# A change to a kernel

A Trainium2 kernel in raw Bass. Each change is traced through the code before it is run; then its result is given, and at the end why.

## The inputs

The reference program's inputs, by name, type and shape:

~~~text
x: float32 [8, 512, 512]
ctx_1024: float32 [8, 120, 512]
mask_Bx1xSxS2_ik1: int32 [8, 1, 512, 120]
L0_xattn_wq: float32 [512, 512]
L0_xattn_bq: float32 [512]
L0_xattn_wk: float32 [512, 512]
L0_xattn_bk: float32 [512]
L0_xattn_wv: float32 [512, 512]
L0_xattn_bv: float32 [512]
L0_xattn_wo: float32 [512, 512]
L0_xattn_bo: float32 [512]
L0_ffn_w1: float32 [2048, 512]
L0_ffn_b1: float32 [2048]
L0_ffn_w2: float32 [512, 2048]
L0_ffn_b2: float32 [512]
~~~

## The kernel

This version passes the check below. Parts that the changes do not touch are left out, as marked.

~~~python
from contextlib import ExitStack
import concourse.bass as bass
from concourse import mybir
ALU = mybir.AluOpType
ACT = mybir.ActivationFunctionType
F32 = mybir.dt.float32
F32R = mybir.dt.float32r
BF16 = mybir.dt.bfloat16
I32 = mybir.dt.int32
U8 = mybir.dt.uint8
AX_X = mybir.AxisListType.X
P = 128
LN_EPS = 1e-5
RMS_EPS = 1e-5
QUANT_FLOOR = 1e-5
QMAX = 127.0
MASKED_SCORE = 1e-9
H_FLOOR = QUANT_FLOOR * RMS_EPS ** 0.5
Y_FLOOR = QUANT_FLOOR * (RMS_EPS * LN_EPS) ** 0.5
MAGIC = 12582912.0
def xattn_bitffn_kernel(nc, x, ctx_in, mask, wq, bq, wk, bk, wv, bv, wo, bo, w1, b1, w2, b2, out):
    NB, S, D = x.shape
    S2 = ctx_in.shape[1]
    F = w1.shape[0]
    HD = 32
    HG = P // HD
    G = D // P
    T = S // P
    KD = D // P
    KF = F // P
    U = G * T
    CH = 512
    FC = F // CH
    GK = HG * S2
    SCALE = float(HD) ** -0.5
    assert S == CH and D == CH and GK <= CH and T == G and FC == 4 and KF == 16
    NU = NB * U
    NT = NB * T
    LAG = 3
    UP0, GELU0, SQ0, ABS0, QH0, DOWN0, YOUT0 = 23, 26, 27, 28, 29, 31, 35
    XR = 7
# ... lines 42 to 49 stand in the diff
        if u == 15 and more:
            PT.append(("k", a + 1, 0))
        if n >= LAG:
            PT.append(("p", n - LAG, 0))
        if u == 7 and more:
            PT.append(("c", a + 1, 0))
        if u == 11 and more:
            PT.append(("x", a + 1, 0))
        if u == 12 and more:
            PT += [("x", a + 1, 1), ("x", a + 1, 2)]
        if u == 13 and more:
            PT.append(("x", a + 1, 3))
        if u == 0:
            AJ.append(("q", a, 1))
        if u == 1:
            AJ.append(("q", a, 2))
        if u == 3 and a > 0:
            AJ += [("o", a - 1, 3), ("w", a - 1, 0)]
        if u in (4, 5, 6) and a > 0:
            AJ.append(("w", a - 1, u - 3))
        if u in (7, 11, 15):
            AJ.append(("o", a, u // 4 - 1))
        if u == 8:
            AJ.append(("q", a, 3))
        if u == 9 and more:
            AJ.append(("k", a + 1, 0))
        if u == 10 and more:
            AJ.append(("v", a + 1, 0))
        if u == 14 and more:
            AJ.append(("q", a + 1, 0))
    PT += [("p", n, 0) for n in range(NU - LAG, NU)]
    AJ.append(("o", NB - 1, 3))
    PT_N = {use: i for i, use in enumerate(PT)}
    AJ_N = {use: i for i, use in enumerate(AJ)}
    PT_ACT = {use: i for i, use in enumerate(use for use in PT if use[0] != "k")}
    AJ_ACT = {use: i for i, use in enumerate(use for use in AJ if use[0] != "w")}
    with ExitStack() as stack:
# ... lines 87 to 92 left out
        ident = sb("ident", [P, P])
# ... lines 94 to 98 left out
        bo_row = sb("bo_row", [P, D])
        b1_row = sb("b1_row", [P, F])
        b2_row = sb("b2_row", [P, D])
        wq_h = sb("wq_h", [P, KD, D], F32R)
        wq_l = sb("wq_l", [P, KD, D], F32R)
        wo_h = sb("wo_h", [P, KD, D], F32R)
        wo_l = sb("wo_l", [P, KD, D], F32R)
        wk_s = sb("wk_s", [P, KD, D])
        wv_s = sb("wv_s", [P, KD, D])
        w1T = sb("w1T", [P, KD, F], BF16)
        w2T = sb("w2T", [P, KF, D], BF16)
        w_abs = sb("w_abs", [P, 2, 4])
        w_mean = sb("w_mean", [P, 2])
        w_inv = sb("w_inv", [P, 2])
        w_deq = sb("w_deq", [P, 2])
        xn = sb("xn", [P, T, D])
        xnT_h = sb("xnT_h", [P, KD, S], F32R)
        xnT_l = sb("xnT_l", [P, KD, S], F32R)
        ctx_k = sb("ctx_k", [P, D])
        ctx_s = ctx_k[0:S2]
        mask_in = ctx_k[:].bitcast(I32)[:, 0:T * S2].rearrange("p (t c) -> p t c", t=T)
        ctxT = sb("ctxT", [P, KD, S2])
        kblk = sb("kblk", [P, G, HG, S2])
        v_s = sb("v_s", [S2, 2, D])
# ... lines 123 to 133 left out
        ln1 = sb("ln1", [P, 3, T])
        x2 = sb("x2", [P, XR, D])
        yw = sb("yw", [P, 2, D])
# ... lines 137 to 139 left out
        y_deq = sb("y_deq", [P, 8])
        q_x = sb("q_x", [P, 2, D], BF16)
        q_xT = sb("q_xT", [P, 3, KD, P], BF16)
        hid = sb("hid", [P, 2, F])
        hs = sb("hs", [P, 7, T])
# ... lines 145 to 151 stand in the diff
        ps_t = [psum(f"ps_t{i}", [P, CH]) for i in range(2)]
        ps_a = psum("ps_a", [P, CH])
        ps_z = psum("ps_z", [P, CH])
# ... lines 155 to 161 stand in the diff
            pt_full pt_evac xT_low k_ready a_full a_evac oT_low
            sc_full sc_masked sc_max exp_done inv_ready prob_ready
# ... lines 164 to 169 stand in the diff
            if count > 0:
                eng.wait_ge(s[name], count)
        x_v = x.rearrange("b (t p) d -> b p t d", p=P)
        xt_v = x.rearrange("b (t p) d -> b t p d", p=P)
        mask_v = mask.rearrange("b o (t p) k -> (b o) p t k", p=P)
# ... lines 175 to 198 stand in the diff
                sp.dma_start(x2[:, k % XR], xt_v[b, t]).then_inc(s[f"res{k % XR}_in"], 16)
            def turn_x(k):
                wait(sp, "qx_ready", k + 1)
                wait(sp, "z_full", FC * (k - 2))
                sp.dma_start_transpose(q_xT[:, k % 3], q_x[:, k % 2]).then_inc(s[f"qxT{k % 3}_in"], 16)
            def turn_h(k):
                wait(sp, "qh_ready", k + 1)
                wait(sp, "y_full", k - 1)
                sp.dma_start_transpose(q_hT[:, k % 2], q_h[:]).then_inc(s[f"qhT{k % 2}_in"], 16)
            def store(k):
                b, t = divmod(k, T)
                wait(sp, "y_evac", k + 1)
                sp.dma_start(out_v[b, t], x2[:, k % XR]).then_inc(s[f"out{k % XR}"], 16)
            def slot(n):
                a, u = divmod(n, U)
                more = a + 1 < NB
                if u == 0:
                    if more:
                        wait(sp, "pt_full", PT_N[("k", a, 0)] + 1)
                        sp.dma_start(mask_in, mask_v[a + 1]).then_inc(s["mask_in"], 16)
# ... lines 219 to 221 left out
                    if more:
                        wait(sp, "hidden_ready", a + 2)
# ... lines 224 to 229 left out
                if u in (6, 7, 10, 11) and a > 0:
                    turn_x(T * (a - 1) + (6, 7, 10, 11).index(u))
                k = tile_at(n, YOUT0)
                if k is not None:
                    store(k)
                if u == 13 and a + 2 < NB:
                    wait(sp, "pt_full", PT_N[("x", a + 1, 3)] + 1)
# ... lines 237 to 276 stand in the diff
            sp.wait_ge(s["wT_full"], 4 * 6)
            for n in range(U, NU):
                slot(n)
            for k in range(28, 31):
                load_residual(k)
# ... lines 282 to 299 left out
        def _(pe):
            def pt_bank(use):
                i = PT_N[use]
                if i >= 2:
                    kind, a, k = PT[i - 2]
                    if kind == "x":
                        wait(pe, "xT_low", KD * a + k + 1)
                    elif kind == "k":
                        wait(pe, "k_ready", a + 1)
                    else:
                        wait(pe, "pt_evac", PT_ACT[PT[i - 2]] + 1)
                return ps_t[i % 2]
            def a_bank(use):
                i = AJ_N[use]
                if i >= 1:
                    kind, a, g = AJ[i - 1]
# ... lines 316 to 319 left out
                    else:
                        wait(pe, "a_evac", AJ_ACT[AJ[i - 1]] + 1)
                return ps_a
            def product3(bank, k, kinds):
                for i, (w, m) in enumerate(kinds):
                    last = nc.tensor.matmul(bank, w, m, start=(k == 0 and i == 0), stop=(k == KD - 1 and i == 2))
                return last
            def turn_xn(a, k):
                bank = pt_bank(("x", a, k))
                wait(pe, "xn_ready", T * (a + 1))
                for t in range(T):
                    last = nc.tensor.transpose(bank[:, t * P:(t + 1) * P], xn[:, t, k * P:(k + 1) * P], ident[:])
                last.then_inc(s["pt_full"], 1)
            def turn_ctx(a):
                bank = pt_bank(("c", a, 0))
                wait(pe, "ctx_in", 16 * (a + 1))
                for k in range(KD):
                    last = nc.tensor.transpose(bank[:, k * S2:(k + 1) * S2], ctx_s[:, k * P:(k + 1) * P],
                                               ident[0:S2, 0:S2])
                last.then_inc(s["pt_full"], 1)
            def turn_keys(a):
                bank = pt_bank(("k", a, 0))
                wait(pe, "a_evac", AJ_ACT[("k", a, 0)] + 1)
                for g in range(G):
                    last = nc.tensor.transpose(bank[:, g * S2:(g + 1) * S2], ctx_s[:, g * P:(g + 1) * P],
                                               ident[0:S2, 0:S2])
                last.then_inc(s["pt_full"], 1)
            def project_ctx(a, what, w):
                bank = a_bank((what, a, 0))
                wait(pe, "pt_evac", PT_ACT[("c", a, 0)] + 1)
                for k in range(KD):
                    last = nc.tensor.matmul(bank[0:S2, :], ctxT[:, k], w[:, k], start=(k == 0), stop=(k == KD - 1))
                last.then_inc(s["a_full"], 1)
            def project_q(a, g):
                bank = a_bank(("q", a, g))
                if g == 0:
                    wait(pe, "xT_low", KD * (a + 1))
                for k in range(KD):
                    wh, wl = wq_h[:, k, g * P:(g + 1) * P], wq_l[:, k, g * P:(g + 1) * P]
                    last = product3(bank[:], k, ((wh, xnT_h[:, k]), (wh, xnT_l[:, k]), (wl, xnT_h[:, k])))
                last.then_inc(s["a_full"], 1)
            def scores(n):
                a, u = divmod(n, U)
                g, t = divmod(u, T)
# ... lines 364 to 370 left out
            def turn_probs(n):
                bank = pt_bank(("p", n, 0))
                wait(pe, "prob_ready", n + 1)
                for i in range(HG):
                    last = nc.tensor.transpose(bank[0:S2, i * P:(i + 1) * P], prob[:, n % 4, i * S2:(i + 1) * S2],
                                               ident[:])
                last.then_inc(s["pt_full"], 1)
            def attend(a, g):
                bank = a_bank(("o", a, g))
# ... lines 380 to 382 left out
                for i in range(HG):
                    h = g * HG + i
                    last = nc.tensor.matmul(bank[i * HD:(i + 1) * HD, :], v_s[:, a % 2, h * HD:(h + 1) * HD],
                                            probT[0:S2, i], start=True, stop=True)
                last.then_inc(s["a_full"], 1)
            def project_out(a, t, bank):
                if t == 0:
                    wait(pe, "oT_low", G * (a + 1))
                if a == 0 and t == 0:
                    pe.wait_ge(s["wo_split"], 1)
                for k in range(KD):
                    oh, ol = oT_h[:, k, t * P:(t + 1) * P], oT_l[:, k, t * P:(t + 1) * P]
# ... lines 395 to 400 stand in the diff
                for i in range(KD):
                    last = nc.tensor.matmul(bank[:], q_xT[:, k % 3, i], w1T[:, i, c * CH:(c + 1) * CH],
                                            start=(i == 0), stop=(i == KD - 1))
                last.then_inc(s["z_full"], 1)
            def ffn_down(k, quarters):
                if quarters[0] == 0:
                    wait(pe, "y_evac", k)
                    wait(pe, f"qhT{k % 2}_in", 16 * (k // 2 + 1))
                for q in quarters:
                    for f in range(4 * q, 4 * q + 4):
                        last = nc.tensor.matmul(ps_y[:], q_hT[:, k % 2, f], w2T[:, f], start=(f == 0),
# ... lines 412 to 430 stand in the diff
                    else:
# ... lines 432 to 439 stand in the diff
                more = a + 1 < NB
                scores(n)
                if u == 15 and more:
                    turn_keys(a + 1)
                if u == 3 and a > 0:
                    attend(a - 1, 3)
                if u in (7, 11, 15):
                    attend(a, u // 4 - 1)
                if n >= LAG:
# ... lines 449 to 458 stand in the diff
                    turn_xn(a + 1, 0)
                if u == 12 and more:
                    turn_xn(a + 1, 1)
                if u == 13 and more:
                    turn_xn(a + 1, 3)
                if u == 0:
                    project_q(a, 1)
                if u == 1:
                    project_q(a, 2)
                if u == 8:
                    project_q(a, 3)
                if u == 14 and more:
                    project_q(a + 1, 0)
                if u == 9 and more:
                    project_ctx(a + 1, "k", wk_s)
# ... lines 474 to 476 left out
                    project_out(a - 1, u - 3, a_bank(("w", a - 1, u - 3)))
                if n >= DOWN0:
                    q = (n - DOWN0) % 4
                    ffn_down((n - DOWN0) // 4, (q,))
                if u == 3 and a > 0:
# ... lines 482 to 496 stand in the diff
                slot(n)
            turn_probs(NU - 3)
            ffn_up(26, 1, ps_z)
            ffn_down(24, (1,))
            turn_probs(NU - 2)
            ffn_up(26, 2, ps_z)
            ffn_down(24, (2,))
            turn_probs(NU - 1)
            ffn_up(26, 3, ps_z)
# ... lines 506 to 525 left out
        def _(act):
            def evac_xn(a, k):
                wait(act, "pt_full", PT_N[("x", a, k)] + 1)
                nc.scalar.copy(xnT_h[:, k], ps_t[PT_N[("x", a, k)] % 2][:]).then_inc(s["pt_evac"], 1)
            def evac_ctx(a):
                wait(act, "pt_full", PT_N[("c", a, 0)] + 1)
                nc.scalar.copy(ctxT[:], ps_t[PT_N[("c", a, 0)] % 2][:, 0:KD * S2].rearrange("p (k c) -> p k c", k=KD)
                               ).then_inc(s["pt_evac"], 1)
            def evac_probs(n):
                a, u = divmod(n, U)
                g, t = divmod(u, T)
                if t == 0 and n > 0:
                    wait(act, "a_full", AJ_N[("o", (n - 1) // U, (n - 1) % U // T)] + 1)
                wait(act, "pt_full", PT_N[("p", n, 0)] + 1)
                nc.scalar.copy(probT[0:S2, :, t * P:(t + 1) * P],
                               ps_t[PT_N[("p", n, 0)] % 2][0:S2, :].rearrange("p (h q) -> p h q", h=HG)
# ... lines 542 to 550 left out
            def evac_keys(a):
                wait(act, "a_full", AJ_N[("k", a, 0)] + 1)
                nc.scalar.copy(ctx_s, ps_a[0:S2, :]).then_inc(s["a_evac"], 1)
# ... lines 554 to 556 left out
            def exps(n):
                wait(act, "sc_max", n + 1)
                for i in range(HG):
                    last = nc.scalar.activation(prob[:, n % 4, i * S2:(i + 1) * S2],
                                                ps_s[n % 3][:, i * S2:(i + 1) * S2], ACT.Exp,
                                                bias=nmax[:, n % 4, i:i + 1], accum_out=psums[:, n % 4, i:i + 1])
                last.then_inc(s["exp_done"], 1)
            def gelu(k):
                wait(act, "z_evac", FC * (k + 1))
                nc.scalar.activation(hid[:, k % 2], hid[:, k % 2], ACT.Gelu).then_inc(s["gelu_done"], 1)
            def square_h(k):
                wait(act, "gelu_done", k + 1)
                if k > 0:
                    wait(act, f"qhT{(k - 1) % 2}_in", 16 * ((k - 1) // 2 + 1))
# ... lines 571 to 585 stand in the diff
                else:
                    dst = w2T[:, 4 * q:4 * q + 4, r * P:(r + 1) * P]
                    src = ps_z[:].rearrange("p (c d) -> p c d", c=4)
                nc.scalar.activation(dst, src, ACT.Copy, bias=-MAGIC).then_inc(s["wT_act"], 1)
            def slot(n):
                a, u = divmod(n, U)
# ... lines 592 to 594 left out
                if u in (7, 11, 15):
                    evac_o(a, u // 4 - 1)
                if n >= LAG:
                    evac_probs(n - LAG)
                exps(n)
# ... lines 600 to 610 stand in the diff
                    evac_xn(a + 1, 0)
                if u == 12 and more:
                    evac_xn(a + 1, 1)
                    evac_xn(a + 1, 2)
                if u == 13 and more:
# ... lines 616 to 623 left out
                if u == 8:
                    evac_q(a, 3)
                if u == 14 and more:
                    evac_q(a + 1, 0)
                if u == 9 and more:
# ... lines 629 to 648 stand in the diff
                slot(n)
            for n in range(NU - LAG, NU):
                evac_probs(n)
            evac_o(NB - 1, 3)
            for k in range(26, NT):
# ... lines 654 to 656 left out
        def _(dve):
            v = nc.vector
            def xT_low(a, k):
                wait(dve, "pt_evac", PT_ACT[("x", a, k)] + 1)
                v.tensor_tensor(xnT_l[:, k], ps_t[PT_N[("x", a, k)] % 2][:], xnT_h[:, k].bitcast(F32), ALU.subtract
                                ).then_inc(s["xT_low"], 1)
            def oT_low(a, g):
                wait(dve, "a_evac", AJ_ACT[("o", a, g)] + 1)
                v.scalar_tensor_tensor(oT_l[:, g], ps_a[:], bv_col[:, g:g + 1], oT_h[:, g].bitcast(F32),
                                       ALU.add, ALU.subtract).then_inc(s["oT_low"], 1)
            def ln1_stats(a, t):
                wait(dve, "x_in", 16 * (a + 1))
                v.bn_stats(out=bn1[:, t], in_=xn[:, t]).then_inc(s["ln1_part"], 1)
                wait(dve, "ln1_part", T * a + t + 1)
                v.bn_aggr(out=mv1[:, t], in_=bn1[:, t]).then_inc(s["ln1_stats"], 1)
            def hide(a, src):
                wait(dve, "mask_in", 16 * (a + 1))
                v.tensor_scalar(hidden_key[:, a % 2], src, 0.0, None, ALU.is_equal).then_inc(s["hidden_ready"], 1)
            def spread_keys(a):
                wait(dve, "pt_full", PT_N[("k", a, 0)] + 1)
                bank = ps_t[PT_N[("k", a, 0)] % 2]
                for i in range(HG):
                    r = slice(i * HD, (i + 1) * HD)
                    last = v.tensor_tensor(kblk[r, :, i], bank[r, 0:G * S2].rearrange("p (g c) -> p g c", g=G),
                                           bk_col[r].unsqueeze(2).to_broadcast([HD, G, S2]), ALU.add)
                last.then_inc(s["k_ready"], 1)
            def softmax_max(n):
                a, u = divmod(n, U)
                sc = ps_s[n % 3][:, 0:GK].rearrange("p (h c) -> p h c", h=HG)
                if u == 0:
                    wait(dve, "hidden_ready", a + 1)
# ... lines 688 to 691 left out
                v.tensor_reduce(out=nmax[:, n % 4], in_=sc, op=ALU.max, axis=AX_X, negate=True
                                ).then_inc(s["sc_max"], 1)
            def invert_sums(n):
                wait(dve, "exp_done", n + 1)
                v.reciprocal(pinv[:, n % 4], psums[:, n % 4]).then_inc(s["inv_ready"], 1)
            def residual(k, bank):
                a, t = divmod(k, T)
                wait(dve, "xres_ready", k + 1)
                v.tensor_tensor(x2[:, k % XR], bank[:], x2[:, k % XR], ALU.add).then_inc(s["x2_ready"], 1)
            def wo_done(k):
                a, t = divmod(k, T)
                wait(dve, "a_full", AJ_N[("w", a, t)] + 1)
            def ln2_scales(k):
# ... lines 705 to 714 left out
                v.tensor_reduce(out=yq[:, 0, t:t + 1], in_=yw[:, k % 2], op=ALU.max, axis=AX_X,
                                apply_absolute_value=True).then_inc(s["y_abs"], 1)
                wait(dve, "y_abs", k + 1)
                v.tensor_scalar(yq[:, 1, t:t + 1], yq[:, 0, t:t + 1], Y_FLOOR, 1.0 / QMAX, ALU.max, ALU.mult
                                ).then_inc(s["y_scales"], 1)
                wait(dve, "y_scales", 2 * k + 1)
                v.reciprocal(yq[:, 2, t:t + 1], yq[:, 1, t:t + 1]).then_inc(s["y_scales"], 1)
            def evac_up(k, c, bank):
# ... lines 723 to 726 left out
                v.scalar_tensor_tensor(hid[:, k % 2, c * CH:(c + 1) * CH], bank[:], y_deq[:, k % 8:k % 8 + 1],
                                       b1_row[:, c * CH:(c + 1) * CH], ALU.mult, ALU.add).then_inc(s["z_evac"], 1)
            def h_scale(k):
                t = k % T
                wait(dve, "gelu_done", k + 1)
                v.tensor_reduce(out=hs[:, 3, t:t + 1], in_=hid[:, k % 2], op=ALU.max, axis=AX_X,
                                apply_absolute_value=True).then_inc(s["h_abs"], 1)
                wait(dve, "h_abs", k + 1)
                v.tensor_scalar(hs[:, 4, t:t + 1], hs[:, 3, t:t + 1], H_FLOOR, 1.0 / QMAX, ALU.max, ALU.mult
                                ).then_inc(s["h_scales"], 1)
                wait(dve, "h_scales", 2 * k + 1)
                v.reciprocal(hs[:, 5, t:t + 1], hs[:, 4, t:t + 1]).then_inc(s["h_scales"], 1)
            def evac_down(k):
                wait(dve, "x2b2_ready", k + 1)
                wait(dve, "hdeq_ready", k + 1)
# ... lines 742 to 775 stand in the diff
                else:
                    dst = w2T[:, 4 * q:4 * q + 4, r * P:(r + 1) * P]
                    src = ps_y[:].rearrange("p (c d) -> p c d", c=4)
                v.tensor_scalar(dst, src, -MAGIC, None, ALU.add).then_inc(s["wT_dve"], 1)
            def slot(n):
                a, u = divmod(n, U)
# ... lines 782 to 790 left out
                if u == 15 and more:
                    spread_keys(a + 1)
# ... lines 793 to 796 left out
                if u in (7, 11, 15):
                    oT_low(a, u // 4 - 1)
                if n >= UP0:
                    evac_up((n - UP0) // FC, (n - UP0) % FC, ps_z)
                if n == 0:
# ... lines 802 to 816 stand in the diff
                    ln2_scales(T * (a - 1) + u - 7)
                k = tile_at(n, ABS0)
                if k is not None:
                    h_scale(k)
                if u == 1 and more:
                    hide(a + 1, mask_in)
                if u in (1, 2) and more:
                    ln1_stats(a + 1, 2 * u - 2)
                    ln1_stats(a + 1, 2 * u - 1)
                if u == 11 and more:
                    xT_low(a + 1, 0)
                if u == 12 and more:
                    xT_low(a + 1, 1)
# ... lines 830 to 849 stand in the diff
                    dve.wait_ge(s["bias_in"], 48)
                slot(n)
            invert_sums(NU - 1)
            h_scale(25)
            for c in range(1, FC):
                evac_up(26, c, ps_z)
# ... lines 856 to 860 left out
            for t in range(2):
                dve.wait_ge(s["a_full"], len(AJ) + t + 1)
# ... lines 863 to 866 left out
            for t in range(2, 4):
                dve.wait_ge(s["a_full"], len(AJ) + t + 1)
# ... lines 869 to 873 left out
                evac_down(k - 2)
                h_scale(k)
            evac_down(NT - 2)
            evac_down(NT - 1)
# ... lines 878 to 891 stand in the diff
                wait(pool, f"res{k % XR}_in", 16 * (k // XR + 1))
                gp.tensor_tensor(x2[:, k % XR], x2[:, k % XR], bo_row[:], ALU.add).then_inc(s["xres_ready"], 1)
            def round_x(k):
                t = k % T
                wait(pool, "y_scales", 2 * k + 2)
                gp.tensor_scalar(yw[:, k % 2], yw[:, k % 2], yq[:, 2, t:t + 1], MAGIC, ALU.mult, ALU.add
                                 ).then_inc(s["y_magic"], 1)
                wait(pool, "y_magic", k + 1)
                if k >= 2:
                    wait(pool, f"qxT{(k - 2) % 3}_in", 16 * ((k - 2) // 3 + 1))
                gp.tensor_scalar(q_x[:, k % 2], yw[:, k % 2], 1.0, -MAGIC, ALU.mult, ALU.add
                                 ).then_inc(s["qx_ready"], 1)
            def y_factor(k):
                t = k % T
                wait(pool, "ln2_stats", k + 1)
                gp.tensor_scalar(yq[:, 3, t:t + 1], mv2[:, t, 1:2], 1.0 + RMS_EPS, RMS_EPS * LN_EPS, ALU.mult, ALU.add
# ... lines 908 to 912 left out
                gp.tensor_tensor(yq[:, 5, t:t + 1], yq[:, 4, t:t + 1], yq[:, 0, t:t + 1], ALU.mult
                                 ).then_inc(s["y_math"], 1)
                wait(pool, "y_math", 3 * k + 3)
                gp.tensor_scalar(y_deq[:, k % 8:k % 8 + 1], yq[:, 5, t:t + 1], QUANT_FLOOR, w_deq[:, 0:1], ALU.max,
                                 ALU.mult).then_inc(s["ydeq_ready"], 1)
            def add_b2(k):
                wait(pool, "y_sub", k + 1)
                gp.tensor_tensor(x2[:, k % XR], x2[:, k % XR], b2_row[:], ALU.add).then_inc(s["x2b2_ready"], 1)
            def normalize(n):
                wait(pool, "inv_ready", n + 1)
                pr = prob[:, n % 4].rearrange("p (h c) -> p h c", h=HG)
                gp.tensor_tensor(pr, pr, pinv[:, n % 4].unsqueeze(2).to_broadcast([P, HG, S2]), ALU.mult
                                 ).then_inc(s["prob_ready"], 1)
            def round_h(k):
# ... lines 927 to 929 left out
                gp.tensor_scalar(hid[:, k % 2], hid[:, k % 2], hs[:, 5, t:t + 1], MAGIC, ALU.mult, ALU.add
                                 ).then_inc(s["h_magic"], 1)
                wait(pool, "h_magic", k + 1)
                gp.tensor_scalar(q_h[:], hid[:, k % 2], 1.0, -MAGIC, ALU.mult, ALU.add).then_inc(s["qh_ready"], 1)
            def h_factor(k):
                t = k % T
                gp.tensor_scalar(hs[:, 1, t:t + 1], hs[:, 0, t:t + 1], 1.0 / F, RMS_EPS, ALU.mult, ALU.add
# ... lines 937 to 940 left out
                wait(pool, "h_rms", 3 * k + 2)
                gp.tensor_tensor(hs[:, 6, t:t + 1], hs[:, 3, t:t + 1], hs[:, 2, t:t + 1], ALU.mult
                                 ).then_inc(s["h_rms"], 1)
                wait(pool, "h_rms", 3 * k + 3)
# ... lines 945 to 954 stand in the diff
                gp.tensor_scalar(piece, piece, MAGIC + 1.0, MAGIC - 1.0, ALU.min, ALU.max
                                 ).then_inc(s["w_ready_pool"], 1)
            def slot(n):
                a, u = divmod(n, U)
# ... lines 959 to 967 left out
                k = tile_at(n, QH0)
                if k is not None:
                    round_h(k)
                if n > 0:
# ... lines 972 to 979 stand in the diff
                    add_b2(T * (a - 1) + u - 8)
                if u == 2 and a > 0:
# ... lines 982 to 988 stand in the diff
            pool.wait_ge(s["consts_pool"], 1)
            gp.affine_select(out=ident[:], in_=ident[:], compare_op=ALU.not_equal, fill=1.0, base=0,
                             pattern=[[-1, P]], channel_multiplier=1).then_inc(s["consts_pool"], 1)
# ... lines 992 to 998 stand in the diff
                slot(n)
            normalize(NU - 1)
            round_h(25)
            h_factor(25)
# ... lines 1003 to 1039 left out
~~~

## The check

Each version is built for the chip and then run in the instruction-level simulator with its race detector on. The run must end, and the outputs must be finite and agree with the reference within bounds. A version can fail by a data race, a semaphore race, a deadlock, NaN or inf, wrong values, a read of memory that it has not written, or a refusal by the build. The simulator fills memory that was never written with NaN and refuses most reads of bytes that still belong to an earlier tile. The race detector takes semaphore waits and drains, with what follows from them, as order. Queue order serves between TensorE's matmuls and transposes, except in the row-tile case below; on another engine it does not order a compute instruction's write after an earlier compute instruction's read, whatever the distance. It also counts as data races, when nothing orders them, two engines on one PSUM bank and 32-partition quadrant, reads included; two matmuls from different row tiles of one tiling mode into one bank and quadrant; and two Pool instructions in which different Q7 cores both read or both write the same 16 partitions, the cores being counted from each operand's start partition. A wait on an engine's compute instruction covers its earlier compute instructions. Most reads of SBUF or PSUM bytes last written under another tensor's name are refused, padding included.

## Change 1, to the kernel above

~~~diff
--- before.py
+++ after.py
@@ -42,8 +42,8 @@
     def tile_at(n, first):
         k, r = divmod(n - first, FC)
         return k if r == 0 and 0 <= k < NT else None
-    PT = [("x", 0, k) for k in range(KD)] + [("c", 0, 0), ("k", 0, 0)]
-    AJ = [("q", 0, 0), ("k", 0, 0), ("v", 0, 0)]
+    PT = [("c", 0, 0), ("k", 0, 0)] + [("x", 0, k) for k in range(KD)]
+    AJ = [("k", 0, 0), ("q", 0, 0), ("v", 0, 0)]
     for n in range(NU):
         a, u = divmod(n, U)
         more = a + 1 < NB
@@ -145,7 +145,7 @@
         h_deq = sb("h_deq", [P, T])
         q_h = sb("q_h", [P, F], BF16)
         q_hT = sb("q_hT", [P, 2, KF, P], BF16)
-        ones = q_hT[:, 0, 0:2].rearrange("p k q -> p (k q)").bitcast(F32)
+        ones = q_xT[:, 0, 0:2].rearrange("p k q -> p (k q)").bitcast(F32)
         mask0_in = yw[:].rearrange("p a d -> p (a d)").bitcast(I32)[:, 0:T * S2].rearrange("p (t c) -> p t c", t=T)
         stage = x2[:, 0:T].rearrange("p t d -> p (t d)")
         ps_s = [psum(f"ps_s{i}", [P, CH]) for i in range(3)]
@@ -155,7 +155,7 @@
         ps_y = psum("ps_y", [P, CH])
         z_tail = (ps_z, ps_s[0], ps_s[1])
         wo_tail = (ps_s[2], ps_t[0], ps_t[1], ps_a)
-        names = """wq_in wk_in wv_in wo_in piece0_in piece1_in piece2_in wq_high wq_split wo_high wo_split bias_in
+        names = """wq_in wk_in wv_in wo_in wq_high wq_split wo_high wo_split bias_in
             bias_col_in x_in ctx_in mask_in consts_pool consts_dve bias_ready kblk_zero
             abs_act abs_dve w_sum w_stats w_round_dve w_round_pool w_ready_dve w_ready_pool wT_full wT_act wT_dve
             ln1_part ln1_stats ln1_math xn_ready hidden_ready
@@ -164,6 +164,7 @@
             xres_ready x2_ready ln2_part ln2_stats y_sub y_abs y_scales y_magic qx_ready y_math ydeq_ready x2b2_ready
             z_full z_evac gelu_done sq_done h_abs h_scales h_magic qh_ready h_rms hdeq_ready y_full y_evac""".split()
         names += [f"res{i}_in" for i in range(XR)] + [f"out{i}" for i in range(XR)]
+        names += [f"piece{p}_in" for p in range(8)]
         names += [f"qxT{i}_in" for i in range(3)] + [f"qhT{i}_in" for i in range(2)]
         s = {n: sem(n) for n in names}
         def wait(eng, name, count):
@@ -175,24 +176,26 @@
         out_v = out.rearrange("b (t p) d -> b t p d", p=P)
         w1_v = w1.rearrange("(j c p) d -> j p c d", p=P, c=KF // 4)
         w2_v = w2.rearrange("(j p) f -> j p f", p=P)
-        PIECE_BUF = (0, 1, 0, 1, 2, 0, 1, 2)
-        piece_bufs = (hid[:, 0], hid[:, 1], stage)
-        SECOND = (5, 6, 7, 0, 1, 2, 3, 4)
-        SECOND_BUF = (0, 1, 2, 0, 1, 2, 0, 1)
-        SECOND_LOADS = (3, 3, 2, 4, 4, 3, 5, 5)
-        WROUND, WTURN = 8, 9
-        def dve_rounds(j):
-            return j % 2 == 0
+        raw2 = [w2T[:, 8 * i:8 * i + 8].rearrange("p k d -> p (k d)").bitcast(F32) for i in range(2)]
+        raw_h = q_hT[:].rearrange("p a k q -> p (a k q)").bitcast(F32)
+        piece_buf = (hid[:, 0], hid[:, 1], raw2[0], raw2[1], raw_h, stage, hid[:, 0], hid[:, 1])
+        TURN = (0, 1, 2, 3, 6, 5, 7, 4)
+        ROUND_AT = (3, 3, 4, 5, 11, 11, 12, 13)
+        TURN_AT = (4, 5, 6, 7, 12, 13, 14, 15)
+        SUM_ACT_AT = {1: 2, 3: 4, 7: 6}
+        SUM_DVE_AT = {1: 3, 5: 5, 8: 7}
+        TOTAL_AT = {2: 0, 9: 1}
+        SCALES_AT = {2: 0, 10: 1}
         block = stack.enter_context(nc.Block())
         @block.sync
         def _(sp):
-            def load_piece(p, buf):
+            def load_piece(p):
                 m, j = divmod(p, 4)
                 if m == 0:
-                    dst, src = piece_bufs[buf].rearrange("p (c d) -> p c d", d=D), w1_v[j]
+                    dst, src = piece_buf[p].rearrange("p (c d) -> p c d", d=D), w1_v[j]
                 else:
-                    dst, src = piece_bufs[buf], w2_v[j]
-                sp.dma_start(dst, src).then_inc(s[f"piece{buf}_in"], 16)
+                    dst, src = piece_buf[p], w2_v[j]
+                sp.dma_start(dst, src).then_inc(s[f"piece{p}_in"], 16)
             def load_residual(k):
                 b, t = divmod(k, T)
                 wait(sp, f"out{k % XR}", 16 * (k // XR))
@@ -237,40 +240,31 @@
                     sp.dma_start(xn[:], x_v[a + 2]).then_inc(s["x_in"], 16)
             sp.dma_start(xn[:], x_v[0]).then_inc(s["x_in"], 16)
             sp.dma_start(ctx_s, ctx_in[0]).then_inc(s["ctx_in"], 16)
+            sp.dma_start(wk_s[:], wk.rearrange("(k p) n -> p k n", p=P)).then_inc(s["wk_in"], 16)
             sp.dma_start(stage.rearrange("p (k n) -> p k n", k=KD), wq.rearrange("(k p) n -> p k n", p=P)
                          ).then_inc(s["wq_in"], 16)
-            sp.dma_start(wk_s[:], wk.rearrange("(k p) n -> p k n", p=P)).then_inc(s["wk_in"], 16)
             sp.dma_start(mask0_in, mask_v[0]).then_inc(s["mask_in"], 16)
             sp.dma_start(wv_s[:], wv.rearrange("(k p) n -> p k n", p=P)).then_inc(s["wv_in"], 16)
-            load_piece(0, 0)
-            load_piece(1, 1)
+            for p in range(4):
+                load_piece(p)
+            wait(sp, "pt_full", PT_N[("k", 0, 0)] + 1)
+            sp.dma_start(mask_in, mask_v[1]).then_inc(s["mask_in"], 16)
             sp.wait_ge(s["wq_split"], 1)
             sp.dma_start(stage.rearrange("p (k n) -> p k n", k=KD), wo.rearrange("(k p) n -> p k n", p=P)
                          ).then_inc(s["wo_in"], 16)
             wait(sp, "pt_full", PT_N[("x", 0, 3)] + 1)
             sp.dma_start(xn[:], x_v[1]).then_inc(s["x_in"], 16)
-            sp.wait_ge(s["abs_act"], 1)
-            load_piece(2, 0)
-            sp.wait_ge(s["abs_dve"], 1)
-            load_piece(3, 1)
+            load_piece(4)
             sp.wait_ge(s["wo_split"], 1)
-            load_piece(4, 2)
-            wait(sp, "pt_full", PT_N[("k", 0, 0)] + 1)
-            sp.dma_start(mask_in, mask_v[1]).then_inc(s["mask_in"], 16)
-            sp.wait_ge(s["abs_act"], 2)
-            load_piece(5, 0)
+            load_piece(5)
             wait(sp, "hidden_ready", 2)
             sp.dma_start(ctx_s, ctx_in[1]).then_inc(s["ctx_in"], 16)
-            sp.wait_ge(s["abs_dve"], 2)
-            load_piece(6, 1)
-            sp.wait_ge(s["abs_act"], 3)
-            load_piece(7, 2)
             for v, dst in ((bo, bo_row), (b1, b1_row), (b2, b2_row)):
                 sp.dma_start(dst[:], v.rearrange("(a d) -> a d", a=1).to_broadcast([P, v.shape[0]])
                              ).then_inc(s["bias_in"], 16)
-            for j in range(3, 8):
-                sp.wait_ge(s["wT_full"], 4 * (j - 2))
-                load_piece(SECOND[j], SECOND_BUF[j])
+            for j in range(2):
+                sp.wait_ge(s["wT_full"], 4 * (j + 1))
+                load_piece(6 + j)
             if NB > 2:
                 wait(sp, "pt_full", PT_N[("x", 1, 3)] + 1)
                 sp.dma_start(xn[:], x_v[2]).then_inc(s["x_in"], 16)
@@ -395,6 +389,9 @@
                     last = product3(bank[:], k, ((oh, wo_h[:, k]), (oh, wo_l[:, k]), (ol, wo_h[:, k])))
                 last.then_inc(s["a_full"], 1)
             def ffn_up(k, c, bank, uses_ago=1):
+                if k == 0 and c == 0:
+                    pe.wait_ge(s["wT_act"], 16)
+                    pe.wait_ge(s["wT_dve"], 16)
                 wait(pe, "z_evac", FC * k + c + 1 - uses_ago)
                 if c == 0:
                     wait(pe, f"qxT{k % 3}_in", 16 * (k // 3 + 1))
@@ -412,19 +409,18 @@
                                                 stop=(f == KF - 1))
                 if quarters[-1] == 3:
                     last.then_inc(s["y_full"], 1)
-            def sum_weights():
-                pe.wait_ge(s["abs_act"], 4)
-                pe.wait_ge(s["abs_dve"], 4)
-                nc.tensor.matmul(ps_z[:, 0:8], ones, w_abs[:].rearrange("p m j -> p (m j)"), start=True, stop=True
-                                 ).then_inc(s["w_sum"], 1)
-            def turn_piece(j):
-                m = SECOND[j] // 4
-                piece = piece_bufs[SECOND_BUF[j]]
-                if dve_rounds(j):
+            def total_weights(m):
+                pe.wait_ge(s["abs_act"], 2 * (m + 1))
+                pe.wait_ge(s["abs_dve"], 2 * (m + 1))
+                wait(pe, "wT_act", 8 * m)
+                nc.tensor.matmul(ps_z[:, 0:4], ones, w_abs[:, m], start=True, stop=True).then_inc(s["w_sum"], 1)
+            def turn_piece(j, quarters):
+                p = TURN[j]
+                if j % 2 == 0:
                     pe.wait_ge(s["w_ready_dve"], j // 2 + 1)
                 else:
                     pe.wait_ge(s["w_ready_pool"], j // 2 + 1)
-                for q in range(4):
+                for q in quarters:
                     if q % 2 == 0:
                         wait(pe, "wT_act", 2 * j + q // 2)
                         bank = ps_z
@@ -432,8 +428,8 @@
                         wait(pe, "wT_dve", 2 * j + q // 2)
                         bank = ps_y
                     for c in range(4):
-                        col = c * D + q * P if m == 0 else (4 * q + c) * P
-                        last = nc.tensor.transpose(bank[:, c * P:(c + 1) * P], piece[:, col:col + P], ident[:])
+                        col = c * D + q * P if p < 4 else (4 * q + c) * P
+                        last = nc.tensor.transpose(bank[:, c * P:(c + 1) * P], piece_buf[p][:, col:col + P], ident[:])
                     last.then_inc(s["wT_full"], 1)
             def slot(n):
                 a, u = divmod(n, U)
@@ -449,10 +445,8 @@
                     turn_probs(n - LAG)
                 if n >= UP0:
                     ffn_up((n - UP0) // FC, (n - UP0) % FC, ps_z)
-                if n == 7:
-                    sum_weights()
-                if WTURN <= n < WTURN + 8:
-                    turn_piece(n - WTURN)
+                if n in TURN_AT:
+                    turn_piece(TURN_AT.index(n), (0, 1))
                 if u == 7 and more:
                     turn_ctx(a + 1)
                 if u == 11 and more:
@@ -482,15 +476,19 @@
                     project_out(a - 1, 0, a_bank(("w", a - 1, 0)))
                 if u == 12 and more:
                     turn_xn(a + 1, 2)
+                if n in TURN_AT:
+                    turn_piece(TURN_AT.index(n), (2, 3))
+                if n in TOTAL_AT:
+                    total_weights(TOTAL_AT[n])
             pe.wait_ge(s["consts_pool"], 2)
-            for k in range(KD):
-                turn_xn(0, k)
             turn_ctx(0)
-            pe.wait_ge(s["wq_split"], 1)
-            project_q(0, 0)
             pe.wait_ge(s["wk_in"], 16)
             project_ctx(0, "k", wk_s)
             turn_keys(0)
+            for k in range(KD):
+                turn_xn(0, k)
+            pe.wait_ge(s["wq_split"], 1)
+            project_q(0, 0)
             pe.wait_ge(s["wv_in"], 16)
             project_ctx(0, "v", wv_s)
             for n in range(NU):
@@ -571,15 +569,14 @@
                 nc.scalar.activation(q_h[:], hid[:, k % 2], ACT.Square, accum_out=hs[:, 0, k % T:k % T + 1]
                                      ).then_inc(s["sq_done"], 1)
             def sum_abs(p):
-                buf = PIECE_BUF[p]
-                act.wait_ge(s[f"piece{buf}_in"], 16 * (PIECE_BUF[:p].count(buf) + 1))
+                act.wait_ge(s[f"piece{p}_in"], 16)
                 if p:
                     act.wait_ge(s["abs_act"], p // 2)
                 m, j = divmod(p, 4)
-                nc.scalar.activation(q_h[:], piece_bufs[buf], ACT.Abs, accum_out=w_abs[:, m, j:j + 1]
+                nc.scalar.activation(q_h[:], piece_buf[p], ACT.Abs, accum_out=w_abs[:, m, j:j + 1]
                                      ).then_inc(s["abs_act"], 1)
             def evac_piece(j, q):
-                m, r = divmod(SECOND[j], 4)
+                m, r = divmod(TURN[j], 4)
                 act.wait_ge(s["wT_full"], 4 * j + q + 1)
                 if m == 0:
                     dst, src = w1T[:, q, r * CH:(r + 1) * CH], ps_z[:]
@@ -600,11 +597,8 @@
                 if n == 0:
                     act.wait_ge(s["wo_in"], 16)
                     nc.scalar.copy(wo_h[:], stage.rearrange("p (k n) -> p k n", k=KD)).then_inc(s["wo_high"], 1)
-                if n in (1, 3, 5):
-                    sum_abs(n + 1)
-                if WTURN <= n < WTURN + 8:
-                    evac_piece(n - WTURN, 0)
-                    evac_piece(n - WTURN, 2)
+                if n in TURN_AT:
+                    evac_piece(TURN_AT.index(n), 0)
                 if u == 7 and more:
                     evac_ctx(a + 1)
                 if u == 11 and more:
@@ -629,20 +623,24 @@
                     evac_keys(a + 1)
                 if u == 10 and more:
                     evac_values(a + 1)
+                if n in TURN_AT:
+                    evac_piece(TURN_AT.index(n), 2)
+                if n in SUM_ACT_AT:
+                    sum_abs(SUM_ACT_AT[n])
                 k = tile_at(n, GELU0)
                 if k is not None:
                     gelu(k)
             for v, dst in ((bq, bq_col), (bk, bk_col), (bv, bv_col)):
                 act.dma_start(dst[:], v.rearrange("(g p) -> p g", p=P), allow_slow_non_contiguous=True
                               ).then_inc(s["bias_col_in"], 16)
+            evac_ctx(0)
+            evac_keys(0)
             act.wait_ge(s["wq_in"], 16)
             nc.scalar.copy(wq_h[:], stage.rearrange("p (k n) -> p k n", k=KD)).then_inc(s["wq_high"], 1)
             for k in range(KD):
                 evac_xn(0, k)
-            evac_ctx(0)
             act.wait_ge(s["bias_ready"], 1)
             evac_q(0, 0)
-            evac_keys(0)
             sum_abs(0)
             evac_values(0)
             for n in range(NU):
@@ -742,34 +740,34 @@
                 wait(dve, "y_full", k + 1)
                 v.scalar_tensor_tensor(x2[:, k % XR], ps_y[:], h_deq[:, k % T:k % T + 1], x2[:, k % XR], ALU.mult,
                                        ALU.add).then_inc(s["y_evac"], 1)
-            def weight_scales():
-                dve.wait_ge(s["w_sum"], 1)
-                v.tensor_reduce(out=w_mean[:], in_=ps_z[:, 0:8].rearrange("p (m j) -> p m j", m=2), op=ALU.add,
-                                axis=AX_X).then_inc(s["w_stats"], 1)
-                dve.wait_ge(s["w_stats"], 1)
-                v.tensor_scalar(w_mean[:], w_mean[:], 1.0 / (D * F), QUANT_FLOOR, ALU.mult, ALU.max
+            def weight_scales(m):
+                dve.wait_ge(s["w_sum"], m + 1)
+                v.tensor_reduce(out=w_mean[:, m:m + 1], in_=ps_z[:, 0:4], op=ALU.add, axis=AX_X
                                 ).then_inc(s["w_stats"], 1)
-                dve.wait_ge(s["w_stats"], 2)
-                v.reciprocal(w_inv[:], w_mean[:]).then_inc(s["w_stats"], 1)
-                v.tensor_scalar(w_deq[:], w_mean[:], 1.0 / QMAX, None, ALU.mult).then_inc(s["w_stats"], 1)
-                dve.wait_ge(s["w_stats"], 4)
+                dve.wait_ge(s["w_stats"], 4 * m + 1)
+                v.tensor_scalar(w_mean[:, m:m + 1], w_mean[:, m:m + 1], 1.0 / (D * F), QUANT_FLOOR, ALU.mult, ALU.max
+                                ).then_inc(s["w_stats"], 1)
+                dve.wait_ge(s["w_stats"], 4 * m + 2)
+                v.reciprocal(w_inv[:, m:m + 1], w_mean[:, m:m + 1]).then_inc(s["w_stats"], 1)
+                v.tensor_scalar(w_deq[:, m:m + 1], w_mean[:, m:m + 1], 1.0 / QMAX, None, ALU.mult
+                                ).then_inc(s["w_stats"], 1)
+                dve.wait_ge(s["w_stats"], 4 * m + 4)
             def sum_abs(p):
-                buf = PIECE_BUF[p]
-                dve.wait_ge(s[f"piece{buf}_in"], 16 * (PIECE_BUF[:p].count(buf) + 1))
+                dve.wait_ge(s[f"piece{p}_in"], 16)
                 m, j = divmod(p, 4)
-                v.tensor_reduce(out=w_abs[:, m, j:j + 1], in_=piece_bufs[buf], op=ALU.add, axis=AX_X,
+                v.tensor_reduce(out=w_abs[:, m, j:j + 1], in_=piece_buf[p], op=ALU.add, axis=AX_X,
                                 apply_absolute_value=True).then_inc(s["abs_dve"], 1)
             def round_piece(j):
-                m = SECOND[j] // 4
-                piece = piece_bufs[SECOND_BUF[j]]
-                dve.wait_ge(s[f"piece{SECOND_BUF[j]}_in"], 16 * SECOND_LOADS[j])
+                m = TURN[j] // 4
+                piece = piece_buf[TURN[j]]
+                dve.wait_ge(s[f"piece{TURN[j]}_in"], 16)
                 v.tensor_scalar(piece, piece, w_inv[:, m:m + 1], MAGIC, ALU.mult, ALU.add
                                 ).then_inc(s["w_round_dve"], 1)
                 dve.wait_ge(s["w_round_dve"], j // 2 + 1)
                 v.tensor_scalar(piece, piece, MAGIC + 1.0, MAGIC - 1.0, ALU.min, ALU.max
                                 ).then_inc(s["w_ready_dve"], 1)
             def evac_piece(j, q):
-                m, r = divmod(SECOND[j], 4)
+                m, r = divmod(TURN[j], 4)
                 dve.wait_ge(s["wT_full"], 4 * j + q + 1)
                 if m == 0:
                     dst, src = w1T[:, q, r * CH:(r + 1) * CH], ps_y[:]
@@ -802,15 +800,13 @@
                     dve.wait_ge(s["wo_high"], 1)
                     v.tensor_tensor(wo_l[:], stage.rearrange("p (k n) -> p k n", k=KD), wo_h[:].bitcast(F32),
                                     ALU.subtract).then_inc(s["wo_split"], 1)
-                if n in (2, 4, 6):
-                    sum_abs(n + 1)
-                if n == 7:
-                    weight_scales()
-                if WTURN <= n < WTURN + 8:
-                    evac_piece(n - WTURN, 1)
-                    evac_piece(n - WTURN, 3)
-                if WROUND <= n < WROUND + 8 and dve_rounds(n - WROUND):
-                    round_piece(n - WROUND)
+                if n in TURN_AT:
+                    evac_piece(TURN_AT.index(n), 1)
+                for j in range(0, 8, 2):
+                    if n == ROUND_AT[j]:
+                        round_piece(j)
+                if n in SUM_DVE_AT:
+                    sum_abs(SUM_DVE_AT[n])
                 if u in (5, 6) and a > 0:
                     ln2_scales(T * (a - 1) + u - 5)
                 if u in (9, 10) and a > 0:
@@ -830,20 +826,28 @@
                     xT_low(a + 1, 2)
                 if u == 13 and more:
                     xT_low(a + 1, 3)
+                if n in TURN_AT:
+                    evac_piece(TURN_AT.index(n), 3)
+                if n in SCALES_AT:
+                    weight_scales(SCALES_AT[n])
             v.memset(masked_c[:], MASKED_SCORE).then_inc(s["consts_dve"], 1)
             v.memset(kblk[:], 0.0).then_inc(s["kblk_zero"], 1)
             for t in range(T):
                 ln1_stats(0, t)
             dve.wait_ge(s["bias_col_in"], 48)
             v.tensor_scalar(bq_col[:], bq_col[:], SCALE, None, ALU.mult).then_inc(s["bias_ready"], 1)
+            for t in (2, 3):
+                dve.wait_ge(s["ln1_math"], 3)
+                v.tensor_scalar(xn[:, t], xn[:, t], ln1[:, 2, t:t + 1], ln1[:, 1, t:t + 1], ALU.add, ALU.mult
+                                ).then_inc(s["xn_ready"], 1)
+            dve.wait_ge(s["kblk_zero"], 1)
+            spread_keys(0)
             dve.wait_ge(s["wq_high"], 1)
             v.tensor_tensor(wq_l[:], stage.rearrange("p (k n) -> p k n", k=KD), wq_h[:].bitcast(F32), ALU.subtract
                             ).then_inc(s["wq_split"], 1)
             for k in range(KD):
                 xT_low(0, k)
             hide(0, mask0_in)
-            dve.wait_ge(s["kblk_zero"], 1)
-            spread_keys(0)
             sum_abs(1)
             for n in range(NU):
                 if n == 2 * U - 9:
@@ -878,14 +882,14 @@
         @block.gpsimd
         def _(pool):
             gp = nc.gpsimd
-            def ln1_apply(a):
+            def ln1_apply(a, tiles):
                 wait(pool, "ln1_stats", T * (a + 1))
                 gp.tensor_scalar(ln1[:, 0], mv1[:, :, 1], LN_EPS, 1.0, ALU.add, ALU.mult).then_inc(s["ln1_math"], 1)
                 wait(pool, "ln1_math", 3 * a + 1)
                 gp.tensor_tensor(ln1[:, 1], ln1[:, 0], neg_half[:], ALU.pow).then_inc(s["ln1_math"], 1)
                 gp.tensor_scalar(ln1[:, 2], mv1[:, :, 0], -1.0, 0.0, ALU.mult, ALU.add).then_inc(s["ln1_math"], 1)
                 wait(pool, "ln1_math", 3 * a + 3)
-                for t in range(T):
+                for t in tiles:
                     gp.tensor_scalar(xn[:, t], xn[:, t], ln1[:, 2, t:t + 1], ln1[:, 1, t:t + 1], ALU.add, ALU.mult
                                      ).then_inc(s["xn_ready"], 1)
             def add_bo(k):
@@ -945,10 +949,10 @@
                 gp.tensor_scalar(h_deq[:, t:t + 1], hs[:, 6, t:t + 1], QUANT_FLOOR, w_deq[:, 1:2], ALU.max, ALU.mult
                                  ).then_inc(s["hdeq_ready"], 1)
             def round_piece(j):
-                m = SECOND[j] // 4
-                piece = piece_bufs[SECOND_BUF[j]]
-                pool.wait_ge(s["w_stats"], 4)
-                pool.wait_ge(s[f"piece{SECOND_BUF[j]}_in"], 16 * SECOND_LOADS[j])
+                m = TURN[j] // 4
+                piece = piece_buf[TURN[j]]
+                pool.wait_ge(s["w_stats"], 4 * m + 4)
+                pool.wait_ge(s[f"piece{TURN[j]}_in"], 16)
                 gp.tensor_scalar(piece, piece, w_inv[:, m:m + 1], MAGIC, ALU.mult, ALU.add
                                  ).then_inc(s["w_round_pool"], 1)
                 pool.wait_ge(s["w_round_pool"], j // 2 + 1)
@@ -972,8 +976,9 @@
                     normalize(n - 1)
                 if k is not None:
                     h_factor(k)
-                if WROUND <= n < WROUND + 8 and not dve_rounds(n - WROUND):
-                    round_piece(n - WROUND)
+                for j in range(1, 8, 2):
+                    if n == ROUND_AT[j]:
+                        round_piece(j)
                 if u in (6, 7) and a > 0:
                     add_b2(T * (a - 1) + u - 6)
                 if u in (10, 11) and a > 0:
@@ -982,7 +987,7 @@
                     add_bo(T * (a - 1))
                     add_bo(T * (a - 1) + 1)
                 if u == 3 and more:
-                    ln1_apply(a + 1)
+                    ln1_apply(a + 1, range(T))
                 if u == 4 and a > 0:
                     add_bo(T * (a - 1) + 2)
             gp.memset(ident[:], 0.0).then_inc(s["consts_pool"], 1)
@@ -992,7 +997,7 @@
             gp.memset(neg_half[:], -0.5).then_inc(s["consts_pool"], 1)
             gp.memset(ones, 1.0).then_inc(s["consts_pool"], 1)
             pool.wait_ge(s["consts_pool"], 4)
-            ln1_apply(0)
+            ln1_apply(0, range(2))
             for n in range(NU):
                 if n == U + 2:
                     pool.wait_ge(s["bias_in"], 48)
~~~

### Trace

1. The diff, in order.
- PT now starts c, k, x0..x3; AJ starts k, q, v. Banks ps_t[0], ps_t[1], ps_a.
- `ones` moves from q_hT to q_xT[:, 0, 0:2].
- Semaphores: piece0..2_in become piece0..7_in, one load each.
- New tables and piece buffers: hid, w2T halves, q_hT, stage.
- SP preamble: wk before wq; pieces 0..3 load at once; the mask of batch 1 loads after pt_full of the keys and before wq_split; later pieces are regated.
- PE: `ffn_up` waits for wT_act and wT_dve 16; the weight total is split into two; turns are split into halves; the preamble is reordered.
- ACT, DVE, Pool: slots follow the tables; DVE normalizes xn tiles 2 and 3 of batch 0, Pool tiles 0 and 1; `spread_keys(0)` moves ahead, while `hide(0, mask0_in)` stays after the `xT_low` calls.

2. PT banks. c is use 0 on ps_t[0], k is use 1 on ps_t[1]. x0 (i=2) waits pt_evac 1, the ctx evacuation. x1 (i=3) waits k_ready 1, given by `spread_keys(0)`. x2 and x3 wait xT_low 1 and 2. DVE runs `spread_keys(0)` before wq_split, and ACT runs `evac_ctx`, `evac_keys`, the wq copy, then `evac_xn`. No engine waits for something behind itself here, so no cycle.

3. AJ. k is use 0; its evacuation gives a_evac 1. `turn_keys(0)` waits `AJ_ACT[("k",0,0)] + 1` = 1. q is use 1 and waits for 1, v is use 2 and waits for 2. ACT evacuates k, q, v in that order. The order agrees.

4. xn. Do DVE's new writes race with its `bn_stats` reads? DVE waits ln1_math 3; Pool issued those after ln1_stats 4, each `bn_aggr` being behind a wait on ln1_part. The reads are therefore complete. ln1[:, 1] and ln1[:, 2] carry increments 2 and 3, so 3 covers both. xn_ready gets 2 from Pool and 2 from DVE; `turn_xn` waits for all 4. Batch 1's increments need x_in 32, whose DMA waits pt_full of x3, after that wait. This closes.

5. `ones`. q_xT slot 0 holds 4*128 bf16, and 256 of them make 128 fp32 columns. Pool writes it and waits consts_pool 4 before `ln1_apply`, so PE is ordered by xn_ready. The last reader is `total_weights(1)` at n=9; `turn_x(0)` comes at n=22 behind qx_ready 1, which follows DVE scales issued after its w_sum 2 wait. Closed.

6. SP mask loads. The issue order is now:
`sp.dma_start(mask0_in, mask_v[0]).then_inc(s["mask_in"], 16)`
then wv and pieces 0..3, then
`wait(sp, "pt_full", PT_N[("k", 0, 0)] + 1)` (value 2)
`sp.dma_start(mask_in, mask_v[1]).then_inc(s["mask_in"], 16)`.
The reader is `hide(0, mask0_in)` with `wait(dve, "mask_in", 16 * (a + 1))` = 16. Can the second load's increments meet that wait?
pt_full 2 comes from `turn_keys(0)`, behind a_evac 1 (ACT's `evac_keys(0)`), a_full 1 (`project_ctx`), pt_evac 1, wk_in 16, ctx_in 16 and consts_pool 2. None of these follows from mask_in or from DVE's `hide(0)`. DVE reaches `hide(0)` only after wq_split and four `xT_low` calls. SP has not waited for wq_split at this point, since that wait is now below the mask load.
So both mask loads can be in flight with nothing ordering the first load's completion before the second's increments.

7. Does a shared SP queue save it? The Trainium skill's DMA page states that completion is not FIFO per issuing engine, and that two DMAs in flight on one semaphore let a wait pass on mixed increments. Nor does the check count queue order between these two loads' increments of `mask_in`. In the old text the second load stood after `sp.wait_ge(s["wo_split"], 1)`, an increment made in DVE slot 0 after `hide(0)`; that wait ordered it. The moved line lost exactly this. The wait for 16 can be met by either load or by a mixture.
The destinations differ (yw and ctx_k), so the two writes do not overlap; the semaphore is what is wrong, with a possible stale read of yw as its consequence. `hide(1)` waits 32, the sum of both, so it is sound.

8. ctx_k itself. Does mask_v[1] overwrite the keys too early? `turn_keys(0)` is the last reader of ctx_s and pt_full 2 covers it; ctx_in[1] waits hidden_ready 2. Closed.

9. Other shared semaphores. Each pieceN_in has one load of 16. bias_in and bias_col_in are waited at 48, their full sum. The second x_in load waits pt_full x3, after `ln1_stats(0, t)`. Only mask_in has the fault.

10. Piece buffers. Pieces 2 and 3 lie in w2T halves and are turned as j=2 and j=3. The first write to w2T as a result is j=4 (piece 6) at n=12, after wT_full exceeds 16. Piece 6 loads into hid[0] after wT_full 4, piece 7 into hid[1] after wT_full 8, which come after turns of j=0 and j=1. Stage: wo waits wq_split, and piece 5 waits wo_split. Piece 4 in q_hT is turned last at n=15, before any use of q_hT by the FFN, which starts at n=23.

11. Totals. For m=0, ACT sums pieces 0 and 2 and DVE sums 1 and 3 by n=1; PE totals at n=2. For m=1, ACT sums 4 and 6 (n=3, 7), DVE sums 5 and 7 (n=5, 8), and PE totals at n=9. Piece 7's load needs wT_full 8, met at n=5. ps_z: `total_weights(1)` waits wT_act 8, four pieces times two. Turn j=0 on ps_z waits w_ready_dve 1, behind `weight_scales(0)`; j=4 waits w_ready_dve 3, behind `weight_scales(1)` at n=10. w_stats counts 4 and 8 match Pool's `4 * m + 4`. No deadlock appears.

12. Halved turns. For j=0: q0 on ps_z waits wT_act 0, q1 on ps_y waits wT_dve 0, q2 waits wT_act 1, q3 waits wT_dve 1. ACT evacuates 0 then 2, DVE 1 then 3, both orders matching. For j=7 the waits are 14 and 15, and the totals reach 16, which `ffn_up(0, 0)` asks for. Closed.

13. Weighing. The banks, piece buffers and totals hold up. The one fault is the mask_in wait for 16, against an unordered second increment of the same semaphore. It stands in the preamble, and the missing order is independent of timing, so a detector that works from ordering should meet it first. The forecast is a semaphore race on mask_in at `hide(0, mask0_in)`; the remaining doubt is whether the detector gives two loads on one queue some order.

Verdict before the run: it fails with a semaphore race (chance of passing: 8 in 100).

### Result

The version failed with a semaphore race.

~~~text
SemaphoreRace: DVE (I-5776) waits for semaphore $112 mask_in >= 16, which can be met by SP (I-56) (incremented it to 16) and also by SP (I-63) (incremented it to 32): on hardware the wait may pass after either.
~~~

## Trying a fix

Steps 6 and 7 found this fault. I-5776 is the wait for 16 in `hide(0, mask0_in)`; I-56 loads `mask_v[0]`, I-63 `mask_v[1]`. The second load must follow that wait, so SP has to wait for `hidden_ready` 1 first.

~~~diff
--- before.py
+++ after.py
@@ -249,4 +249,5 @@
                 load_piece(p)
             wait(sp, "pt_full", PT_N[("k", 0, 0)] + 1)
+            wait(sp, "hidden_ready", 1)
             sp.dma_start(mask_in, mask_v[1]).then_inc(s["mask_in"], 16)
             sp.wait_ge(s["wq_split"], 1)
~~~

`hide(0)` increments `hidden_ready` after its `mask_in` wait, so the second load is now ordered behind that wait. Everything DVE needs up to there, including wq, wv and pieces 0 to 3, is issued earlier, and nothing there needs wo, so no cycle appears. `hidden_ready` 2 needs `mask_in` 32 and cannot come early. The main risk is another fault in the change, hidden behind this one. Chance of passing: 83 in 100.

The patched version passed the check.

The patched version passes, so the order through `hidden_ready` cures the fault; it was not run on a chip. "The second load must follow that wait" and "SP has to wait for `hidden_ready` 1" are too strong: a wait of SP for `mask_in` 16 before the second load, or a semaphore of its own for one mask load, with `hide` adapted, would also do. Up to `hide(0, mask0_in)` DVE needs neither wv nor pieces 0 to 3; from SP it needs, directly or through PE and ACT, the loads of x, ctx, wk, wq and the first mask, which are all issued earlier. The patch gives up an overlap: SP issues the wo load only after `hide(0, mask0_in)`, where wq_split alone held it before.

## Why change 1 failed

The rule is that of a wait for at least a count: an increment that it did not count is safe when ordered after the wait, or after the increments that it counted. The `wo_split` wait gave the former before the change. So did SP's wait for `abs_dve` 1 above it, an increment that DVE made in `sum_abs(1)` after `hide(0, mask0_in)`; step 7 left this out, so the order lost was not "exactly" that of `wo_split`.

A chip could be harmed: by the Trainium skill's page "DMA: Bandwidth & Descriptors", partitions can still be stale, here old bytes of yw (not run).

The trace in hindsight. Steps 6 and 7 decided it: the gate that the change gave the second mask load does not follow from `hide(0, mask0_in)`, and a shared queue does not supply the order. Step 13's doubt, whether the detector orders two loads on one queue, is settled for these two loads' increments of `mask_in`: it does not.

Step 9's finding that only mask_in has the fault agrees with the patched version, which passes. Step 8's reading of ctx_k is not contradicted, since the patched version keeps the wait for pt_full 2 before the load. Steps 10 to 12 rested partly on left-out slot lines.

To carry over. When a DMA load that shares a semaphore with an earlier load is moved up a queue, check that its new gate still follows from the consumer's wait on the earlier load's count or from the earlier load's full completion, because without either both loads in flight can meet that wait together.
